# Slot inversion hosted by token phases: one-hot place matrices built four at a time on the Vector engine, with a new inversion and listing schedule

A Trainium2 kernel in raw Bass, reviewed for correctness before it was run.

## The reference

~~~python
import numpy as np
import jax
import jax.numpy as jnp
def _softmax(x, axis=-1):
    return jax.nn.softmax(x, axis=axis)
def _gelu(x):
    return jax.nn.gelu(x, approximate=True)
def _silu(x):
    return jax.nn.silu(x)
def _sigmoid(x):
    return jax.nn.sigmoid(x)
def _layernorm(x, axis=-1, eps=1e-05):
    m = jnp.mean(x, axis=axis, keepdims=True)
    v = jnp.var(x, axis=axis, keepdims=True)
    return (x - m) / jnp.sqrt(v + eps)
def _scatter_add(tgt, idx, src, axis=0):
    return tgt.at[idx].add(src)
def _segment_sum(src, seg, n):
    return jax.ops.segment_sum(src, seg, n)
kernel_name = 'mk_macaron_d1_jaxref_r4_7b093c'
def setup_inputs(seed: int=0):
    np.random.seed(seed)
    _w = jnp.asarray
    def _L0_attn_setup():
        import jax, jax.numpy as jnp
        import numpy as np
        import math
        D_MODEL = 256
        N_HEADS = 16
        HEAD_DIM = D_MODEL // N_HEADS
        CTX_LEN = 256
        POOL_OUT = 64
        def _heads(x):
            B, S, _ = x.shape
            return x.reshape(B, S, N_HEADS, HEAD_DIM)
        def _cross_attn(seq, ctx, Wq, Wk, Wv, Wo):
            B, S, _ = seq.shape
            Q = _heads(seq @ Wq)
            K = _heads(ctx @ Wk)
            V = _heads(ctx @ Wv)
            scale = 1.0 / math.sqrt(HEAD_DIM)
            scores = jnp.einsum('bqhd,bkhd->bhqk', Q, K) * scale
            probs = jax.nn.softmax(scores, axis=-1)
            out = jnp.einsum('bhqk,bkhd->bqhd', probs, V).reshape(B, S, D_MODEL)
            return out @ Wo
        def _causal_self_attn(x, Wq, Wk, Wv, Wo):
            B, S, _ = x.shape
            Q = _heads(x @ Wq)
            K = _heads(x @ Wk)
            V = _heads(x @ Wv)
            scale = 1.0 / math.sqrt(HEAD_DIM)
            scores = jnp.einsum('bqhd,bkhd->bhqk', Q, K) * scale
            causal = jnp.tril(jnp.ones((S, S), dtype=bool))
            scores = jnp.where(causal[None, None], scores, -jnp.inf)
            probs = jax.nn.softmax(scores, axis=-1)
            out = jnp.einsum('bhqk,bkhd->bqhd', probs, V).reshape(B, S, D_MODEL)
            return out @ Wo
        key = jax.random.key(seed)
        ks = jax.random.split(key, 8)
        s = 1.0 / math.sqrt(D_MODEL)
        return {'hidden_states': jax.random.normal(ks[0], (2, 4096, D_MODEL), dtype=jnp.float32), 'Wq': jax.random.normal(ks[1], (D_MODEL, D_MODEL), dtype=jnp.float32) * s, 'Wk': jax.random.normal(ks[2], (D_MODEL, D_MODEL), dtype=jnp.float32) * s, 'Wv': jax.random.normal(ks[3], (D_MODEL, D_MODEL), dtype=jnp.float32) * s, 'Wo': jax.random.normal(ks[4], (D_MODEL, D_MODEL), dtype=jnp.float32) * s, 'W1': jax.random.normal(ks[5], (D_MODEL, D_MODEL // 2), dtype=jnp.float32) * s, 'b1': jnp.zeros((D_MODEL // 2,), dtype=jnp.float32), 'W2': jax.random.normal(ks[6], (D_MODEL // 2, D_MODEL), dtype=jnp.float32) * (1.0 / math.sqrt(D_MODEL // 2)), 'b2': jnp.zeros((D_MODEL,), dtype=jnp.float32)}
    _L0_attn_in = _L0_attn_setup()
    def _L0_ffn_setup():
        import jax, jax.numpy as jnp
        import numpy as np
        DIM = 256
        EXPERT_DIM = 128
        N_EXPERTS = 16
        TOPK = 2
        SHARED_HIDDEN = EXPERT_DIM * TOPK
        B, T = (4, 256)
        def _moe_forward(x, router_w, router_bias, up_proj, gate_proj, down_proj, sh_gate, sh_up, sh_down):
            Bb, Tt, D = x.shape
            flat = x.reshape(Bb * Tt, D)
            N = flat.shape[0]
            logits = flat @ router_w.T
            topk_scores, topk_idx = jax.lax.top_k(logits + router_bias, TOPK)
            topk_scores = jax.nn.softmax(topk_scores, axis=-1)
            combine = jnp.zeros((N, N_EXPERTS), flat.dtype)
            combine = combine.at[jnp.arange(N)[:, None], topk_idx].add(topk_scores)
            up_all = jnp.einsum('nd,kde->nke', flat, up_proj)
            gate_all = jnp.einsum('nd,kde->nke', flat, gate_proj)
            hidden = jax.nn.silu(gate_all) * up_all
            down_all = jnp.einsum('nke,ked->nkd', hidden, down_proj)
            out = jnp.einsum('nk,nkd->nd', combine, down_all)
            sh_hidden = jax.nn.silu(flat @ sh_gate.T) * (flat @ sh_up.T)
            out = out + sh_hidden @ sh_down.T
            return out.reshape(Bb, Tt, D)
        key = jax.random.key(seed)
        ks = jax.random.split(key, 9)
        std = 0.02
        return {'x': jax.random.normal(ks[0], (B, T, DIM), jnp.float32), 'router_w': jax.random.normal(ks[1], (N_EXPERTS, DIM), jnp.float32) * std, 'router_bias': jnp.zeros((N_EXPERTS,), jnp.float32), 'up_proj': jax.random.normal(ks[2], (N_EXPERTS, DIM, EXPERT_DIM), jnp.float32) * std, 'gate_proj': jax.random.normal(ks[3], (N_EXPERTS, DIM, EXPERT_DIM), jnp.float32) * std, 'down_proj': jax.random.normal(ks[4], (N_EXPERTS, EXPERT_DIM, DIM), jnp.float32) * std, 'sh_gate': jax.random.normal(ks[5], (SHARED_HIDDEN, DIM), jnp.float32) * std, 'sh_up': jax.random.normal(ks[6], (SHARED_HIDDEN, DIM), jnp.float32) * std, 'sh_down': jax.random.normal(ks[7], (DIM, SHARED_HIDDEN), jnp.float32) * std}
    _L0_ffn_in = _L0_ffn_setup()
    _d = {'L0_attn_hidden_states': _L0_attn_in['hidden_states'], 'L0_attn_Wq': _L0_attn_in['Wq'], 'L0_attn_Wk': _L0_attn_in['Wk'], 'L0_attn_Wv': _L0_attn_in['Wv'], 'L0_attn_Wo': _L0_attn_in['Wo'], 'L0_attn_W1': _L0_attn_in['W1'], 'L0_attn_b1': _L0_attn_in['b1'], 'L0_attn_W2': _L0_attn_in['W2'], 'L0_attn_b2': _L0_attn_in['b2'], 'L0_ffn_router_w': _L0_ffn_in['router_w'], 'L0_ffn_router_bias': _L0_ffn_in['router_bias'], 'L0_ffn_up_proj': _L0_ffn_in['up_proj'], 'L0_ffn_gate_proj': _L0_ffn_in['gate_proj'], 'L0_ffn_down_proj': _L0_ffn_in['down_proj'], 'L0_ffn_sh_gate': _L0_ffn_in['sh_gate'], 'L0_ffn_sh_up': _L0_ffn_in['sh_up'], 'L0_ffn_sh_down': _L0_ffn_in['sh_down']}
    _x0 = _d['L0_attn_hidden_states']
    _d['L0_attn_hidden_states'] = jax.random.normal(jax.random.fold_in(jax.random.key(seed), 1), (4, 2048, 256), dtype=_x0.dtype)
    del _x0
    return _d
def reference(L0_attn_hidden_states, L0_attn_Wq, L0_attn_Wk, L0_attn_Wv, L0_attn_Wo, L0_attn_W1, L0_attn_b1, L0_attn_W2, L0_attn_b2, L0_ffn_router_w, L0_ffn_router_bias, L0_ffn_up_proj, L0_ffn_gate_proj, L0_ffn_down_proj, L0_ffn_sh_gate, L0_ffn_sh_up, L0_ffn_sh_down):
    def _L0_attn_ref(hidden_states, Wq, Wk, Wv, Wo, W1, b1, W2, b2):
        import jax, jax.numpy as jnp
        import numpy as np
        import math
        D_MODEL = 256
        N_HEADS = 16
        HEAD_DIM = D_MODEL // N_HEADS
        CTX_LEN = 256
        POOL_OUT = 64
        def _heads(x):
            B, S, _ = x.shape
            return x.reshape(B, S, N_HEADS, HEAD_DIM)
        def _cross_attn(seq, ctx, Wq, Wk, Wv, Wo):
            B, S, _ = seq.shape
            Q = _heads(seq @ Wq)
            K = _heads(ctx @ Wk)
            V = _heads(ctx @ Wv)
            scale = 1.0 / math.sqrt(HEAD_DIM)
            scores = jnp.einsum('bqhd,bkhd->bhqk', Q, K) * scale
            probs = jax.nn.softmax(scores, axis=-1)
            out = jnp.einsum('bhqk,bkhd->bqhd', probs, V).reshape(B, S, D_MODEL)
            return out @ Wo
        def _causal_self_attn(x, Wq, Wk, Wv, Wo):
            B, S, _ = x.shape
            Q = _heads(x @ Wq)
            K = _heads(x @ Wk)
            V = _heads(x @ Wv)
            scale = 1.0 / math.sqrt(HEAD_DIM)
            scores = jnp.einsum('bqhd,bkhd->bhqk', Q, K) * scale
            causal = jnp.tril(jnp.ones((S, S), dtype=bool))
            scores = jnp.where(causal[None, None], scores, -jnp.inf)
            probs = jax.nn.softmax(scores, axis=-1)
            out = jnp.einsum('bhqk,bkhd->bqhd', probs, V).reshape(B, S, D_MODEL)
            return out @ Wo
        B, S, D = hidden_states.shape
        initial = hidden_states[:, :CTX_LEN]
        remaining = hidden_states[:, CTX_LEN:]
        comp = jax.nn.relu(initial @ W1 + b1) @ W2 + b2
        comp = comp.reshape(B, POOL_OUT, CTX_LEN // POOL_OUT, D).mean(axis=2)
        remaining_out = _cross_attn(remaining, comp, Wq, Wk, Wv, Wo)
        initial_out = _causal_self_attn(initial, Wq, Wk, Wv, Wo)
        return jnp.concatenate([initial_out, remaining_out], axis=1)
    def _L0_ffn_ref(x, router_w, router_bias, up_proj, gate_proj, down_proj, sh_gate, sh_up, sh_down):
        import jax, jax.numpy as jnp
        import numpy as np
        DIM = 256
        EXPERT_DIM = 128
        N_EXPERTS = 16
        TOPK = 2
        SHARED_HIDDEN = EXPERT_DIM * TOPK
        B, T = (4, 256)
        def _moe_forward(x, router_w, router_bias, up_proj, gate_proj, down_proj, sh_gate, sh_up, sh_down):
            Bb, Tt, D = x.shape
            flat = x.reshape(Bb * Tt, D)
            N = flat.shape[0]
            logits = flat @ router_w.T
            topk_scores, topk_idx = jax.lax.top_k(logits + router_bias, TOPK)
            topk_scores = jax.nn.softmax(topk_scores, axis=-1)
            combine = jnp.zeros((N, N_EXPERTS), flat.dtype)
            combine = combine.at[jnp.arange(N)[:, None], topk_idx].add(topk_scores)
            up_all = jnp.einsum('nd,kde->nke', flat, up_proj)
            gate_all = jnp.einsum('nd,kde->nke', flat, gate_proj)
            hidden = jax.nn.silu(gate_all) * up_all
            down_all = jnp.einsum('nke,ked->nkd', hidden, down_proj)
            out = jnp.einsum('nk,nkd->nd', combine, down_all)
            sh_hidden = jax.nn.silu(flat @ sh_gate.T) * (flat @ sh_up.T)
            out = out + sh_hidden @ sh_down.T
            return out.reshape(Bb, Tt, D)
        return _moe_forward(x, router_w, router_bias, up_proj, gate_proj, down_proj, sh_gate, sh_up, sh_down)
    x = L0_attn_hidden_states
    x = x + 0.5 * _L0_ffn_ref(_layernorm(x, axis=-1), L0_ffn_router_w, L0_ffn_router_bias, L0_ffn_up_proj, L0_ffn_gate_proj, L0_ffn_down_proj, L0_ffn_sh_gate, L0_ffn_sh_up, L0_ffn_sh_down)
    x = x + _L0_attn_ref(_layernorm(x, axis=-1), L0_attn_Wq, L0_attn_Wk, L0_attn_Wv, L0_attn_Wo, L0_attn_W1, L0_attn_b1, L0_attn_W2, L0_attn_b2)
    x = x + 0.5 * _L0_ffn_ref(_layernorm(x, axis=-1), L0_ffn_router_w, L0_ffn_router_bias, L0_ffn_up_proj, L0_ffn_gate_proj, L0_ffn_down_proj, L0_ffn_sh_gate, L0_ffn_sh_up, L0_ffn_sh_down)
    return x
_drawn_inputs = setup_inputs
def setup_inputs(seed=0):
    import zlib
    import numpy as np
    out = dict(_drawn_inputs(seed))
    spreads = {'L0_attn_b1': (0.0, 0.1), 'L0_attn_b2': (0.0, 0.1), 'L0_ffn_router_bias': (0.0, 0.8)}
    factors = {'L0_ffn_router_w': 8.0,
     'L0_ffn_up_proj': 7.934,
     'L0_ffn_gate_proj': 8.0,
     'L0_ffn_down_proj': 7.925,
     'L0_ffn_sh_gate': 3.824,
     'L0_ffn_sh_up': 3.765,
     'L0_ffn_sh_down': 3.765}
    for name, (base, spread) in spreads.items():
        noise = np.random.default_rng([zlib.crc32(name.encode()), seed]).standard_normal(out[name].shape)
        drawn = base * np.exp(spread * noise) if base else spread * noise
        out[name] = jnp.asarray(drawn.astype(out[name].dtype))
    for name, factor in factors.items():
        out[name] = (out[name] * factor).astype(out[name].dtype)
    return out
~~~

## The kernel before

This version passed the check below.

Parts that the change does not touch are left out, as marked.

~~~python
from contextlib import ExitStack
import concourse.bass as bass
from concourse import mybir
F32 = mybir.dt.float32
F32R = mybir.dt.float32r
BF16 = mybir.dt.bfloat16
I32 = mybir.dt.int32
U32 = mybir.dt.uint32
U16 = mybir.dt.uint16
ALU = mybir.AluOpType
ACT = mybir.ActivationFunctionType
AX = mybir.AxisListType
ds = bass.ds
P = 128
B, S, D = 4, 2048, 256
KC = D // P
NE = 16
EH = 128
SH = 256
TB = S // P
PB = TB // 2
PARTS = {0: ((0, 1, 2), (3,)), 1: ((0, 1), (2,), (3,))}
# ... lines 23 to 26 left out
EA = max(sum(part_pairs(p) for p in parts) for parts in PARTS.values())
INVERSE = 2 * TB
BUILT = 8
HOSTED = 24
LARGEST = [max(part_pairs(parts[n]) for parts in PARTS.values() if n < len(parts)) for n in range(3)]
H, HD = 16, 16
CTX = 256
CK = 64
EPS = 1e-5
SCALE = HD ** -0.5
MASKED = -1.0e30
RSQRT_GUESS = float(0x5F3759DF)
NEWTON = 3
ROUND = 12582912.0
LN_STEPS = 8 + 3 * NEWTON
NS = 4
# ... lines 43 to 79 left out
def macaron_kernel(nc, x_in, wq, wk, wv, wo, w1, b1, w2, b2, rw_t, rbias, up, gate, down,
                   shg_t, shu_t, shd_t, out, plan):
    ctx = ExitStack()
    with ctx:
        def sb(name, shape, dt=F32):
            return ctx.enter_context(nc.sbuf_tensor(name, shape, dt))
        def signal(name, per=1, head=4):
            return Signal(ctx.enter_context(nc.semaphore(name)), per, head)
        norm_d = nc.dram_tensor("normalised_by_token", [B * S, D], F32).ap()
        norm_v = norm_d.rearrange("(g t p) d -> g p t d", t=2, p=P)
        ys = [nc.dram_tensor(f"slot_results{i}", [2 * n * P, D], F32).ap() for i, n in enumerate(LARGEST)]
        acc_d = nc.dram_tensor("partial_sums", [B * S, D], F32).ap()
# ... lines 92 to 117 left out
        ones_b = sb("ones_bf16", [P, P], BF16)
        iota_f = sb("iota", [P, P])
        token_f = sb("token_of_batch_plus_one", [P, TB])
        page_start = sb("first_slot_of_page", [P, 1])
        digits = sb("digit_of_page", [P, 32])
        restart = sb("restart", [P, NE, TB])
        ident_b = sb("identity_bf16", [P, P], BF16)
        mask_q = sb("mask_query_key", [P, P], BF16)
# ... lines 126 to 146 left out
        def xa(i):
            return xa_four[:, i % 6] if i % 6 < 4 else (xa_fifth, xa_sixth)[i % 6 - 4]
        pt_packed = flat(pt)
        def exps_of(n):
            s_ = n % SELF_SLOTS
            return pt_packed[:, s_ * 3 * P:(s_ + 1) * 3 * P] if s_ < 5 else \
                flat((work[:, 0], xa_sixth)[s_ - 5])[:, 0:3 * P]
        xt_f = work[:, 0].rearrange("p a b -> p (a b)").rearrange("p (c n) -> p c n", c=KC)
        q_h = sb("queries_high", [P, 2, KC, 2 * P], F32R)
        q_l = sb("queries_low", [P, 2, KC, 2 * P], F32R)
        k_h = sb("keys_high", [P, KC, CTX], F32R)
        k_l = sb("keys_low", [P, KC, CTX], F32R)
        kc_h = sb("compressed_keys_high", [P, KC, 2 * CK], F32R)
        kc_l = sb("compressed_keys_low", [P, KC, 2 * CK], F32R)
# ... lines 161 to 180 left out
        rsq = sb("rsqrt_steps", [P, PB, 2])
        logits = sb("logits", [P, NS, 2, NE])
        cmask = flat(logits[:])[:, 0:P]
        top = sb("top_values", [P, TB, 8])
        topi = sb("top_indices", [P, TB, 8], U32)
        topf = sb("top_indices_float", [P, 2, TB])
        pair_work = xa_four.rearrange("p a b c -> p (a b c)")
        expert_work = pair_work[:, 2 * NE * TB:5 * NE * TB]
        onehot = pair_work[:, 0:2 * NE * TB].rearrange("p (k e t) -> p k e t", k=2, e=NE)
        rank, tot, incl = (expert_work[:, n * NE * TB:(n + 1) * NE * TB].rearrange("p (e t) -> p e t", e=NE) for n in range(3))
        place_one = [(k_h, k_l)[n // 4].rearrange("p a b -> p (a b)")[:, (n % 4) * P:(n % 4 + 1) * P] for n in range(BUILT)]
        page_one = [q_h.rearrange("p a b c -> p (a b c)")[:, n * P:(n + 1) * P] for n in range(BUILT)]
        pagef = sb("page_of_choice", [P, 2, TB])
        placef = sb("place_in_page_of_choice", [P, 2, TB])
        listed_f = sb("rows_of_slots_float", [P, 2 * max(LARGEST)])
        listed = sb("rows_of_slots", [P, 2 * EA], U32)
        listed_w = sb("rows_of_slots_work", [P, 2 * max(LARGEST)])
        owner = sb("expert_of_page", [P, 1])
        passed = sb("experts_before_page", [P, 1])
        beyond = sb("page_beyond_expert", [P, NE])
        picked = sb("picked", [P, NE, TB], BF16)
        fresh = sb("fresh_slots_of_expert", [P, NE])
        fresh_in = sb("fresh_slots_up_to_expert", [P, NE])
        step_up = sb("fresh_page_minus_open_page", [P, NE])
        filled = sb("minus_free_slots_of_expert", [P, NE])
        open_end = sb("end_of_open_page", [P, NE])
        taken = sb("slots_taken", [P, 1])
        slotf = sb("slot_float", [P, 2, TB])
        slot = sb("slot", [P, B, 2, TB], U32)
        wexp = sb("weight_exp", [P, 3, TB])
        wts = sb("weights", [P, B, 2, TB])
        inv = sb("inverted_sums", [P, 2 * 2 * P // 32, 2])
        table = sb("experts_of_four_pairs", [1, EA // 4], I32)
        bank = [ctx.enter_context(nc.psum_tensor(f"bank{i}", [P, 512], F32)) for i in range(8)]
# ... lines 215 to 236 left out
        gu_hid = signal("shared_hidden", 2)
        dn_pe = signal("shared_down_multiplied")
        t_out = signal("token_sums_ready")
        route = signal("route_steps", 1, 0)
        route_pe = signal("ranks_counted", 1, 0)
        words_pe = signal("page_experts_packed", 1, 0)
        route_act = signal("route_exp", 1, 0)
        routed = signal("slots_ready", 1, 0)
        table_ready = signal("expert_table_ready", 1, 0)
        placed = signal("places_ready", 1, 0)
        built = signal("place_and_page_built", 2, 0)
        inverted = signal("slots_inverted", 1, BUILT)
        list_step = signal("rows_of_slots_steps", 3, 0)
        list_ready = signal("rows_of_slots_ready", 1, 0)
        norm_stored = [signal(f"normalised_rows_stored{i}", 16, 0) for i in range(NS)]
        slots_in = [signal(f"slot_rows_in{i}", 32, 0) for i in range(NS)]
        gathered = [signal(f"gathered{i}", 64, 0) for i in range(2)]
        last_in = [signal(f"last_results_in{i}", 64, 0) for i in range(2)]
        last_out = signal("last_rows", 4)
        finals_in = [signal(f"final_results_gathered{i}", 64, 0) for i in range(PB)]
        e_tr = signal("slot_rows_transposed")
        e_high = signal("slot_high_split")
        e_low = signal("slot_low_split")
        e_gu = signal("expert_gate_up_multiplied")
        e_tanh = signal("expert_tanh")
# ... lines 262 to 312 left out
        for n, (kind, layer, b, last) in enumerate(plan):
# ... lines 314 to 318 left out
            if kind == "E":
                ph.update(e=count["E"], r=n, parts=[])
                for part in b:
                    batches = PARTS[layer][part]
                    first = sum(part_pairs(p) for p in PARTS[layer][:part])
                    ph["parts"].append({"n": part, "batches": batches, "pairs": part_pairs(batches), "first": first,
                                        "table": sum(len(PARTS[q]) for q in range(layer)) + part + 1,
                                        "lists": sum(len(PARTS[q]) for q in range(layer)) + part + 1})
                    all_pairs += part_pairs(batches)
                    count["E"] += part_pairs(batches)
# ... lines 329 to 375 left out
        LN_GROUPS = {"T": ((0, 2), (2, PB)), "A": ((0, 1), (1, 2)) + tuple((i, i + 2) for i in range(2, PB, 2))}
# ... lines 377 to 386 left out
        def _(sp):
            for m, w in enumerate((shg_t, shu_t)):
                sp.dma_start(raw[:, m, :, :], w.rearrange("(k p) h -> p k h", p=P)).then_inc(raw_in[m].sem, 16)
            sp.dma_start(rw, rw_t.rearrange("(k p) e -> p k e", p=P)).then_inc(weights_in.sem, 16)
            sp.dma_start(rb[:], rbias.rearrange("(a e) -> a e", a=1).broadcast_to([P, NE])).then_inc(weights_in.sem, 16)
            sp.dma_start(sd[:], shd_t.rearrange("(k p) d -> p k d", p=P)).then_inc(weights_in.sem, 16)
            for dst, src in ((wk_s, wk), (wv_s, wv), (wo_s, wo), (w1_s, w1)):
# ... lines 394 to 526 left out
        def _(gp):
# ... lines 528 to 613 left out
            def gather(ph, a, b):
# ... lines 615 to 623 left out
                if ph["last"] and b == PB:
                    for n in range(PB, PB * len(ph["last"])):
                        last_pair(ph, n)
            def gather_all(ph):
# ... lines 628 to 649 left out
                                                  bass.IndirectOffsetOnAxis(ap=listed[:, page:page + 1], axis=0))\
                                .then_inc(slots_in[i % NS].sem, 16)
                        if ph["last"] and i >= begin and i % 2 == 0:
                            last_pair(ph, (i - begin) // 2)
                    first += part["pairs"]
                if ph["last"]:
                    for n in range((ph["pairs"] - begin) // 2, PB):
                        last_pair(ph, n)
            def build(ph, n):
                g, t, k = ph["r"] * INVERSE + n, n // 2, n % 2
                width = inverse_width(ph)
                gp.wait_ge(inverted.sem, inverted.freed(g, BUILT))
                gp.tensor_scalar(place_one[n % BUILT], iota_f[:], placef[:, k, t:t + 1], None, ALU.is_equal)\
                    .then_inc(built.sem, 1)
                gp.tensor_scalar(page_one[n % BUILT][:, 0:width], iota_f[:, 0:width], pagef[:, k, t:t + 1],
                                 token_f[:, t:t + 1], ALU.is_equal, ALU.mult).then_inc(built.sem, 1)
            for ph in phases:
                if ph["opens"] and ph["kind"] != "A":
                    if ph["kind"] == "E":
                        slot_rows(ph)
                    gather(ph["opens"], 0, 2)
                if ph["kind"] == "T" and ph["hosts"]:
                    gp.wait_ge(placed.sem, ph["hosts"]["r"] + 1)
                    for n in range(INVERSE):
                        build(ph["hosts"], n)
                elif ph["kind"] == "E" and not ph["opens"]:
                    slot_rows(ph)
                elif ph["kind"] == "A":
# ... lines 678 to 683 left out
        def _(act):
# ... lines 685 to 705 left out
            def tokens(ph):
# ... lines 707 to 712 left out
                for sig in sums_stored:
                    act.wait_ge(sig.sem, 8 * ph["combined"])
                if not ph["chained"] and not ph["joined"]:
                    apply(ph, 0)
                    apply(ph, 1)
                for i in range(PB + 1):
                    if i < PB and not (i == 0 and (ph["chained"] or ph["joined"])):
                        high(ph, i)
                    if i == PB and ph["next"]:
                        high(ph["next"], 0)
                    if i:
                        tanh(i - 1)
                    if i + 2 < PB:
                        apply(ph, i + 2)
                    if i >= PB - 1 and ph["next"]:
                        apply(ph["next"], i - PB + 1)
                if ph["opens"]:
                    act.wait_ge(dn_pe.sem, dn_pe.done(ph["t"] + PB - 2))
# ... lines 731 to 776 left out
            def attention(ph):
# ... lines 778 to 801 left out
                def context():
# ... lines 803 to 807 left out
                    act.wait_ge(s_kv.sem, s_kv.done(b, 1))
                    act.activation(flat(k_h[:]), bank[2][:], ACT.Copy).then_inc(s_kh.sem, 1)
                    act.wait_ge(s_h.sem, s_h.done(b))
                    act.activation(hc[:], bank[7][:, 0:CTX], ACT.Relu, bias=b1_s[:, 0:1]).then_inc(s_hc.sem, 1)
# ... lines 812 to 872 left out
        def _(dve):
# ... lines 874 to 898 left out
            def tokens(ph):
# ... lines 900 to 905 left out
                def bias(i, s):
                    g = ph["t"] + i
                    dve.wait_ge(logits_dve.sem, logits_dve.done(g))
                    dve.tensor_tensor(logits[:, s], logits[:, s], rb[:].unsqueeze(1).broadcast_to([P, 2, NE]), ALU.add)                        .then_inc(chosen.sem, 1)
                def choose(i, s):
                    g = ph["t"] + i
# ... lines 912 to 929 left out
                def weight_differences():
                    dve.wait_ge(chosen.sem, chosen.done(ph["t"] + PB - 1, 3))
                    dve.tensor_tensor(wexp[:, 0, :], top[:, :, 1], top[:, :, 0], ALU.subtract).then_inc(route.sem, 1)
                hosted = route_slots(ph["hosts"], bank[1 if ph["chained"] else 5]) if ph["hosts"] else None
                listed_late = phases[ph["n"] - 1]["hosts"] if ph["chained"] else None
                if not ph["chained"] and not ph["joined"]:
                    rows_statistics(ph, 0)
                    rows_statistics(ph, 1)
# ... lines 938 to 940 left out
                for i in range(PB + 2):
                    if i < PB and not (i == 0 and (ph["chained"] or ph["joined"])):
                        low(ph, i)
                    if i == PB + 1 and ph["next"]:
                        low(ph["next"], 0)
                    if ph["chained"]:
                        if i == 0:
                            next(hosted)
                        if i == 2:
                            next(hosted)
                    else:
                        if i == 0 and not ph["joined"]:
                            for n in range(5, PB):
                                rows_statistics(ph, n)
                            layer_norm(ph, 2)
                        if hosted and i < ROUTE_CHUNKS:
                            next(hosted)
                    if 1 <= i <= PB:
                        evacuate_logits(i - 1, (i - 1) % NS)
                        hidden(i - 1, (i - 1) % NS)
                        bias(i - 1, (i - 1) % NS)
                    if i >= 2:
                        sums(i - 2, (i - 2) % NS)
                    if 1 <= i <= PB:
                        choose(i - 1, (i - 1) % NS)
                    if ph["chained"] or ph["joined"]:
                        if i in (1, 2):
                            rows_statistics(ph, 2 + 2 * i)
                            rows_statistics(ph, 3 + 2 * i)
                        if i == 2:
                            layer_norm(ph, 4)
                    if ph["opens"] and i >= PB - 1:
                        attention_head(ph["opens"], i - PB + 1)
                    if ph["chained"]:
                        if i == 3:
                            next(hosted)
                            if listed_late:
                                list_slots(listed_late)
                        if i == (4 if ph["next"] else 3) or i == 5:
                            next(hosted)
                    if ph["next"]:
                        if i == PB - 2:
                            rows_statistics(ph["next"], 0)
                            rows_statistics(ph["next"], 1)
                            layer_norm(ph["next"], 0)
                        if i == PB:
                            weight_differences()
                            rows_statistics(ph["next"], 2)
                            rows_statistics(ph["next"], 3)
                        if i == PB + 1:
                            layer_norm(ph["next"], 2)
                if not ph["next"]:
                    if hosted:
                        list_slots(ph["hosts"])
                    weight_differences()
                dve.drain().then_inc(phase_done["dve"].sem, 1)
            def statistics(x, i):
                for t in range(2):
                    dve.bn_stats(bst[:, i, t, :], x[:, t, :]).then_inc(ln_stats.sem, 1)
            def layer_norm(ph, i):
                g = ln_group(ph, i)
                k = slice(*groups_of(ph)[g - ph["ln_groups"]])
                even, odd = bst[:, k, :, 0:3], bst[:, k, :, 3:6]
                def small(n, ins):
                    ins.then_inc(ln_small.sem, 1)
                def after(n):
# ... lines 1007 to 1032 left out
            def route_slots(ph, counted):
                n = [ROUTE_D]
                def step(ins):
                    n[0] += 1
                    ins.then_inc(route.sem, 1)
                    return n[0]
                def after(k):
                    dve.wait_ge(route.sem, ph["route"] + k)
                def spread(a):
                    return a.unsqueeze(2).broadcast_to([P, NE, TB])
                dve.wait_ge(chosen.sem, chosen.done(ph["t"] + PB - 1))
                a = step(dve.tensor_copy(topf[:].rearrange("p k t -> p t k"), topi[:, :, 0:2]))
                after(a)
                for k in range(2):
                    a = step(dve.tensor_tensor(onehot[:, k], iota_f[:, 0:NE].unsqueeze(2).broadcast_to([P, NE, TB]),
                                               topf[:, k, :].unsqueeze(1).broadcast_to([P, NE, TB]), ALU.is_equal))
                after(a)
                a = step(dve.tensor_tensor(flat(picked[:]), flat(onehot[:, 0]), flat(onehot[:, 1]), ALU.add))
# ... lines 1051 to 1058 left out
                dve.wait_ge(route_pe.sem, ph["r"] + 1)
                before, totals = counted[:, 0:NE * TB], counted[:, NE * TB:2 * NE * TB]
                a = step(dve.tensor_copy(flat(tot[:]), totals))
                after(a)
# ... lines 1063 to 1068 left out
                step(dve.tensor_tensor(flat(rank[:]), flat(rank[:]), flat(incl[:]), ALU.add))
                a = step(dve.tensor_scalar(fresh[:], incl[:, :, TB - 1], (P - 1) / 2, 1.0 / P, ALU.add, ALU.mult))
                after(a)
                a = step(dve.tensor_scalar(fresh[:], fresh[:], ROUND, None, ALU.add))
# ... lines 1073 to 1076 left out
                a = step(dve.tensor_tensor_scan(fresh_in[:], ones_f[:, 0:NE], fresh[:], taken[:, 0:1], ALU.mult, ALU.add))
                step(dve.tensor_tensor(filled[:], incl[:, :, TB - 1], fresh[:], ALU.subtract))
                after(a)
                a = step(dve.tensor_tensor(step_up[:], fresh_in[:], fresh[:], ALU.subtract))
# ... lines 1081 to 1102 left out
                after(a)
                dve.scalar_tensor_tensor(placef[:], pagef[:], -float(P), slotf[:], ALU.mult, ALU.add).then_inc(placed.sem, 1)
                yield
                a = step(dve.tensor_scalar(beyond[:], fresh_in[:], page_start[:, 0:1], None, ALU.is_le))
# ... lines 1107 to 1124 left out
                a = step(dve.scalar_tensor_tensor(wts[:, ph["b"], 1, :], wexp[:, 1, :], 0.5, wexp[:, 2, :],
                                                  ALU.mult, ALU.mult))
                assert n[0] == ROUTE + ROUTE_RESET * ph["start"]
                yield
            def build(ph, n):
                g, t, k = ph["r"] * INVERSE + n, n // 2, n % 2
                width = inverse_width(ph)
                dve.wait_ge(placed.sem, ph["r"] + 1)
                dve.wait_ge(inverted.sem, inverted.freed(g, BUILT))
                dve.tensor_scalar(place_one[n % BUILT], iota_f[:], placef[:, k, t:t + 1], None, ALU.is_equal)                    .then_inc(built.sem, 1)
                dve.tensor_scalar(page_one[n % BUILT][:, 0:width], iota_f[:, 0:width], pagef[:, k, t:t + 1],
                                  token_f[:, t:t + 1], ALU.is_equal, ALU.mult).then_inc(built.sem, 1)
            def list_slots(ph):
                r, width = ph["r"], inverse_width(ph)
                found = bank[5][:, NE * TB:NE * TB + width]
                dve.wait_ge(inverted.sem, inverted.done(r * INVERSE + INVERSE - 1))
                if ph["end"]:
                    dve.wait_ge(words_pe.sem, ph["table"] + 1)
                dve.tensor_scalar(listed_w[:, 0:width], found, 0.0, float(ph["b"] * S - 1), ALU.is_gt, ALU.mult)                    .then_inc(list_step.sem, 1)
                dve.tensor_tensor(listed_f[:, 0:width], found, listed_f[:, 0:width], ALU.add).then_inc(list_step.sem, 1)
                dve.wait_ge(list_step.sem, list_step.done(r, 2))
                dve.tensor_tensor(listed_f[:, 0:width], listed_f[:, 0:width], listed_w[:, 0:width], ALU.add)                    .then_inc(list_step.sem, 1)
                if ph["end"]:
                    pairs, first = part_pairs(PARTS[ph["layer"]][ph["part"]]), ph["first"]
                    dve.wait_ge(list_step.sem, list_step.done(r, 3))
# ... lines 1150 to 1152 left out
            def experts(ph):
# ... lines 1154 to 1171 left out
                def sum_two(j):
                    for s in range(2):
                        last_sum(ph, 2 * j + s, s)
                host, between = ph["hosts"], None
                hosted = route_slots(host, bank[5]) if host else None
                def between(i):
                    if i < ROUTE_CHUNKS:
                        next(hosted)
                    for n in range(3 * (i - ROUTE_CHUNKS), 3 * (i - ROUTE_CHUNKS) + 3):
                        if 0 <= n < INVERSE:
                            build(host, n)
                    if i == LISTED_AT:
                        list_slots(host)
                begun = HOSTED if host else NS
                summed = PB // 2 if ph["last"] else 0
                def tail(i):
                    if ph["opens"] and -2 <= i <= 0:
                        attention_head(ph["opens"], i + 2)
                bodies = (ph["pairs"] - begun) // NS - summed - (ph["opens"] is not None)
                spans = [(bodies, None, None), (summed, sum_two, None)]
                steps(dve, ph["pairs"], [(0, low), (1, hidden), (2, turned)], spans=spans, head=begun,
# ... lines 1193 to 1218 left out
            def attention(ph):
# ... lines 1220 to 1242 left out
                def norm(i):
# ... lines 1244 to 1254 left out
                    dve.transpose(flat(xt_f).rearrange("p (b m r) -> p b m r", m=2, r=HD),
                                  inv[:].unsqueeze(3).broadcast_to([P, 2 * 2 * P // 32, 2, HD])).then_inc(a_den.sem, 1)
                    dve.wait_ge(a_den.sem, a_den.done(a))
                    dve.tensor_tensor(flat(xt_f), bank[6][:], flat(xt_f), ALU.mult).then_inc(a_norm.sem, 1)
# ... lines 1259 to 1264 left out
                def context(b):
# ... lines 1266 to 1272 left out
                    for m in range(2):
                        dve.scalar_tensor_tensor(flat(q_l[:, m]), bank[1][:], parity[:, m:m + 1],
                                                 flat(q_h[:, m]).bitcast(F32), ALU.mult, ALU.subtract)\
                            .then_inc(a_ql.sem, 1)
# ... lines 1277 to 1334 left out
            for ph in phases:
                if not ph["chained"]:
                    fence(dve, "dve", ph["n"])
                {"T": tokens, "E": experts, "C": combine, "A": attention}[ph["kind"]](ph)
# ... lines 1339 to 1341 left out
        def _(pe):
            for sig in (inverted, tr_pe, logits_pe, gu_pe, dn_pe, e_tr, e_gu, e_htr, e_dn, a_tr, a_q, a_mtr,
                        a_wo, x_sm, x_st, x_pv, s_kv, s_h, s_cp, s_ckv, s_sm, s_st, s_pv):
                pe.sem_inc(sig.sem, sig.head * sig.per)
            pe.wait_ge(gp_step.sem, GP_STEPS)
            pe.wait_ge(consts.sem, 1)
            def turned(out_, in_):
                return pe.transpose(out_, in_, ident[:])
            def turn_pair(src, b, last_sem):
                for k in range(KC):
                    for t in range(2):
                        m = turned(bank[b][:, (2 * k + t) * P:(2 * k + t + 1) * P], src(t, k))
                m.then_inc(last_sem, 1)
            def three(out_, lh, ll, rh, rl, first, last):
                pe.matmul(out_, lh, rh, start=first, stop=False)
                pe.matmul(out_, lh, rl, start=False, stop=False)
                return pe.matmul(out_, ll, rh, start=False, stop=last)
            def ranks(ph, into):
                pe.wait_ge(route.sem, ph["route"] + ROUTE_PICKED)
                pe.matmul(into[:, 0:NE * TB], below[:], flat(picked[:]), start=True, stop=True)
                pe.matmul(into[:, NE * TB:2 * NE * TB], ones_b[:], flat(picked[:]), start=True, stop=True)\
                    .then_inc(route_pe.sem, 1)
            def invert(ph, a, b):
                width = inverse_width(ph)
                for n in range(a, b):
                    pe.wait_ge(built.sem, built.done(ph["r"] * INVERSE + n))
                    pe.matmul(bank[5][:, NE * TB:NE * TB + width], place_one[n % BUILT], page_one[n % BUILT][:, 0:width],
                              start=n == 0, stop=n == INVERSE - 1).then_inc(inverted.sem, 1)
                if b == INVERSE and ph["end"]:
                    pe.wait_ge(route.sem, ph["route"] + ROUTE_OWNED + ROUTE_RESET * ph["start"])
                    pe.matmul(bank[5][0:1, WORDS:WORDS + 32], owner[:], digits[:], start=True, stop=True)\
                        .then_inc(words_pe.sem, 1)
            def token_turn(ph, i):
                g, k = ph["t"] + i, i % 2
                pe.wait_ge(ln_rows.sem, ln_rows.done(ph["ln"] + i))
                pe.wait_ge(tr_low.sem, tr_low.freed(g, 2))
                if i == 3 and ph["chained"]:
                    r = ph["hosts"]
                    pe.wait_ge(route.sem, r["route"] + ROUTE_PICKED + ROUTE_RESET * r["start"] + 2)
                turn_pair(lambda t, c: xn[:, i % NS, t, c * P:(c + 1) * P], k, tr_pe.sem)
# ... lines 1382 to 1404 left out
            def tokens(ph):
                turn = token_turn
                def down_(i, s):
# ... lines 1408 to 1414 left out
                    m.then_inc(dn_pe.sem, 1)
                listed_late = phases[ph["n"] - 1]["hosts"] if ph["chained"] else None
                inverted_by = INVERTED_BY if not ph["chained"] else INVERTED_CHAINED if ph["next"] else INVERTED_LAST
                for i in range(PB + 2):
                    if i < PB and not (i == 0 and ph["chained"] or i < 2 and ph["joined"]):
                        turn(ph, i)
                    if i == PB and ph["next"]:
                        turn(ph["next"], 0)
                    if i == 2 and ph["chained"]:
                        pe.wait_ge(tr_low.sem, tr_low.done(ph["t"] + 1))
                        ranks(ph["hosts"], bank[1])
                    if 1 <= i <= PB and not (i == 1 and ph["joined"]):
                        token_gate_up(ph, i - 1)
                    if i >= 2:
                        down_(i - 2, (i - 2) % NS)
                    if i == PB + 1 and ph["opens"]:
                        rows_turned(ph["opens"], 0)
                    if listed_late and i < 4:
                        invert(listed_late, INVERTED_LATE[i], INVERTED_LATE[i + 1])
                    if ph["hosts"]:
                        if i == 1 and not ph["chained"]:
                            ranks(ph["hosts"], bank[5])
                        if i >= 4:
                            invert(ph["hosts"], inverted_by[i - 4], inverted_by[i - 3])
                pe.drain().then_inc(phase_done["pe"].sem, 1)
            def experts(ph):
                pe.wait_ge(table_ready.sem, ph["parts"][0]["table"])
                if ph["layer"] == 0:
                    pe.wait_ge(raw_split.sem, raw_split.done(NE + 1))
                    pe.wait_ge(weights_in.sem, 16 * 4)
                words = pe.alloc_register(f"words{ph['n']}")
                known = {}
                def keep():
                    known["old"] = known["new"] = pe.snap(words, min_val=0, max_val=2 ** 31 - 1)
                def recall(i, s):
                    if s == 0 and not (isinstance(i, int) and i == 0):
                        keep()
                def look_up(i, s):
# ... lines 1453 to 1455 left out
                def experts_of(s, lag):
                    word = known["old" if s > (s + lag) % NS else "new"]
                    return [(word >> 4 * (2 * s + t)) & (NE - 1) for t in range(2)]
                def turn(i, s):
                    g, k = ph["e"] + i, s % 2
# ... lines 1461 to 1485 left out
                    pe.wait_ge(e_out.sem, e_out.freed(g, 2))
                    for t, e in enumerate(experts_of(s, 3)):
                        m = pe.matmul(bank[6 + k][:, t * D:(t + 1) * D], ht[:, k, t * P:(t + 1) * P],
                                      ed[:, ds(e, 1), :].rearrange("p a d -> p (a d)"), start=True, stop=True)
                    m.then_inc(e_dn.sem, 1)
                def part_ready(part):
                    return lambda: pe.wait_ge(table_ready.sem, part["table"])
                def between(i):
                    if i == 1:
                        ranks(ph["hosts"], bank[5])
                    n = 3 * (i - ROUTE_CHUNKS - 2)
                    if 0 <= n < INVERSE:
                        invert(ph["hosts"], n, min(n + 3, INVERSE))
                begun = HOSTED if ph["hosts"] else NS
                head, spans = begun, []
                for part in ph["parts"]:
                    spans.append(((part["pairs"] - head) // NS, None, part_ready(part)))
                    head = max(0, head - part["pairs"])
                steps(pe, ph["pairs"], [(0, recall), (0, turn), (1, gate_up), (0, look_up), (2, turn_hidden), (3, down_)],
                      spans=spans, end=keep, head=begun, between=between if ph["hosts"] else None)
                if ph["opens"]:
                    rows_turned(ph["opens"], 0)
            def attention(ph):
                if ph["a"] == 0:
                    pe.wait_ge(attn_in.sem, 16 * 8)
# ... lines 1511 to 1632 left out
            def self_scores_turned(ph, b):
# ... lines 1634 to 1641 left out
                def score(w):
# ... lines 1643 to 1654 left out
                    for g in range(4):
                        diagonal = bank[2 + g][:].rearrange("p (t k) -> p t k", t=2)[:, :, 0:P]
                        pe.matmul(diagonal, ident_b[:], mask_k[:].unsqueeze(1).broadcast_to([P, 2, P]),
                                  start=False, stop=True).then_inc(s_st.sem, 1)
                def value(w):
# ... lines 1660 to 1694 left out
            def scores_turned(ph, i):
                for c in range(2):
                    cols = slice(c * 2 * P, (c + 1) * 2 * P)
                    for n, (k_, q_) in enumerate(((kc_h, q_h), (kc_h, q_l), (kc_l, q_h))):
                        for g in range(4):
                            pe.matmul(bank[2 + g][:, cols], k_[group[g], c, :], q_[group[g], i % 2, c, :],
# ... lines 1701 to 1720 left out
            for ph in phases:
                if not ph["chained"]:
                    fence(pe, "pe", ph["n"])
                {"T": tokens, "E": experts, "C": lambda ph: None, "A": attention}[ph["kind"]](ph)
                if ph["kind"] != "T":
                    pe.drain().then_inc(phase_done["pe"].sem, 1)
def flat(a):
    n = len(a.shape)
    if n == 2:
        return a
    names = " ".join("abcd"[:n - 1])
    return a.rearrange(f"p {names} -> p ({names})")
ROUTE_D = 1
ROUTE_PICKED = 5
ROUTE_OWNED = ROUTE_PICKED + 28
ROUTE_RESET = 5
ROUTE = ROUTE_OWNED + 7
ROUTE_CHUNKS = 5
LISTED_AT = 18
WORDS = NE * TB + P
INVERTED_BY = (0, 4, 8, 13, 18, 25, 32)
INVERTED_CHAINED = (0, 0, 3, 8, 13, 18, 18)
INVERTED_LATE = (18, 18, 23, 28, 32)
INVERTED_LAST = (0, 0, 4, 9, 14, 20, 32)
GP_STEPS = 39
SELF_SLOTS = 7
def make_plan():
    plan = [("T", 0, b, ()) for b in range(B)] + [("E", 0, (0, 1), ())]
    for b in range(B - 1):
        plan += [("A", 0, b, ()), ("T", 1, b, ())]
    return plan + [("E", 1, (0,), ()), ("A", 0, B - 1, (0, 1)), ("T", 1, B - 1, ()), ("E", 1, (1, 2), (2,)),
                   ("C", 1, B - 1, ())]
PLAN = make_plan()
_INS = ["L0_attn_hidden_states", "L0_attn_Wq", "L0_attn_Wk", "L0_attn_Wv", "L0_attn_Wo", "L0_attn_W1", "L0_attn_b1",
        "L0_attn_W2", "L0_attn_b2", "L0_ffn_router_w", "L0_ffn_router_bias", "L0_ffn_up_proj", "L0_ffn_gate_proj",
        "L0_ffn_down_proj", "L0_ffn_sh_gate", "L0_ffn_sh_up", "L0_ffn_sh_down"]
_TURNED = {"L0_ffn_router_w", "L0_ffn_sh_gate", "L0_ffn_sh_up", "L0_ffn_sh_down"}
def kernel(**inputs):
# ... lines 1759 to 1763 left out
    for name in _INS:
        a = _np.ascontiguousarray(inputs[name].T if name in _TURNED else inputs[name])
        arrays[f"in_{name}"] = a
        args.append(nc.dram_tensor(f"in_{name}", a.shape, mybir.dt.from_np(a.dtype), kind="ExternalInput").ap())
    out = nc.dram_tensor("out", inputs[_INS[0]].shape, F32, kind="ExternalOutput").ap()
    macaron_kernel(nc, *args, out, PLAN)
    r = _run(nc, [arrays], core_ids=[0])
    return r.results[0]["out"]
~~~

## The change

While a token phase hosts the routing of an earlier batch, the slot-to-token inversion needs 32 one-hot place matrices and 32 page matrices. The change takes the place matrices off GpSimd: the Vector engine builds four with one `tensor_tensor`, into four 512-column buffers over `k_h`, `k_l` and the two halves of `q_l`, counted by a new semaphore `places`. GpSimd keeps only the page matrices, so the inversion can finish one trip earlier. The tables `INVERTED_BY` and `INVERTED_LAST` are moved forward to match, and `list_slots` runs inside the loop at `i == PB` instead of after it.

~~~diff
--- before.py
+++ after.py
@@ -189,8 +189,13 @@
         onehot = pair_work[:, 0:2 * NE * TB].rearrange("p (k e t) -> p k e t", k=2, e=NE)
         rank, tot, incl = (expert_work[:, n * NE * TB:(n + 1) * NE * TB].rearrange("p (e t) -> p e t", e=NE) for n in range(3))
         place_one = [(k_h, k_l)[n // 4].rearrange("p a b -> p (a b)")[:, (n % 4) * P:(n % 4 + 1) * P] for n in range(BUILT)]
         page_one = [q_h.rearrange("p a b c -> p (a b c)")[:, n * P:(n + 1) * P] for n in range(BUILT)]
+        place_four = [flat(k_h[:]), flat(k_l[:])] + [flat(q_l[:, m]) for m in range(2)]
+        def place_of(ph, n, hosted_by):
+            if hosted_by == "E":
+                return place_one[n % BUILT]
+            return place_four[n // 4 % len(place_four)][:, n % 4 * P:(n % 4 + 1) * P]
         pagef = sb("page_of_choice", [P, 2, TB])
         placef = sb("place_in_page_of_choice", [P, 2, TB])
         listed_f = sb("rows_of_slots_float", [P, 2 * max(LARGEST)])
         listed = sb("rows_of_slots", [P, 2 * EA], U32)
@@ -245,8 +250,9 @@
         table_ready = signal("expert_table_ready", 1, 0)
         placed = signal("places_ready", 1, 0)
         built = signal("place_and_page_built", 2, 0)
         inverted = signal("slots_inverted", 1, BUILT)
+        places = signal("four_places_built", 1, 0)
         list_step = signal("rows_of_slots_steps", 3, 0)
         list_ready = signal("rows_of_slots_ready", 1, 0)
         norm_stored = [signal(f"normalised_rows_stored{i}", 16, 0) for i in range(NS)]
         slots_in = [signal(f"slot_rows_in{i}", 32, 0) for i in range(NS)]
@@ -658,12 +664,10 @@
             def build(ph, n):
                 g, t, k = ph["r"] * INVERSE + n, n // 2, n % 2
                 width = inverse_width(ph)
                 gp.wait_ge(inverted.sem, inverted.freed(g, BUILT))
-                gp.tensor_scalar(place_one[n % BUILT], iota_f[:], placef[:, k, t:t + 1], None, ALU.is_equal)\
-                    .then_inc(built.sem, 1)
                 gp.tensor_scalar(page_one[n % BUILT][:, 0:width], iota_f[:, 0:width], pagef[:, k, t:t + 1],
-                                 token_f[:, t:t + 1], ALU.is_equal, ALU.mult).then_inc(built.sem, 1)
+                                 token_f[:, t:t + 1], ALU.is_equal, ALU.mult).then_inc(built.sem, 2)
             for ph in phases:
                 if ph["opens"] and ph["kind"] != "A":
                     if ph["kind"] == "E":
                         slot_rows(ph)
@@ -954,8 +958,11 @@
                                 rows_statistics(ph, n)
                             layer_norm(ph, 2)
                         if hosted and i < ROUTE_CHUNKS:
                             next(hosted)
+                        if hosted:
+                            for j in PLACES_AT.get(i, ()):
+                                build_places(ph["hosts"], j)
                     if 1 <= i <= PB:
                         evacuate_logits(i - 1, (i - 1) % NS)
                         hidden(i - 1, (i - 1) % NS)
                         bias(i - 1, (i - 1) % NS)
@@ -968,8 +975,10 @@
                             rows_statistics(ph, 2 + 2 * i)
                             rows_statistics(ph, 3 + 2 * i)
                         if i == 2:
                             layer_norm(ph, 4)
+                    if i == PB and hosted and not ph["next"]:
+                        list_slots(ph["hosts"])
                     if ph["opens"] and i >= PB - 1:
                         attention_head(ph["opens"], i - PB + 1)
                     if ph["chained"]:
                         if i == 3:
@@ -977,8 +986,10 @@
                             if listed_late:
                                 list_slots(listed_late)
                         if i == (4 if ph["next"] else 3) or i == 5:
                             next(hosted)
+                        for j in (PLACES_LATE if ph["next"] else PLACES_LAST).get(i, ()):
+                            build_places(ph["hosts"], j)
                     if ph["next"]:
                         if i == PB - 2:
                             rows_statistics(ph["next"], 0)
                             rows_statistics(ph["next"], 1)
@@ -989,10 +1000,8 @@
                             rows_statistics(ph["next"], 3)
                         if i == PB + 1:
                             layer_norm(ph["next"], 2)
                 if not ph["next"]:
-                    if hosted:
-                        list_slots(ph["hosts"])
                     weight_differences()
                 dve.drain().then_inc(phase_done["dve"].sem, 1)
             def statistics(x, i):
                 for t in range(2):
@@ -1133,8 +1142,16 @@
                 dve.wait_ge(inverted.sem, inverted.freed(g, BUILT))
                 dve.tensor_scalar(place_one[n % BUILT], iota_f[:], placef[:, k, t:t + 1], None, ALU.is_equal)                    .then_inc(built.sem, 1)
                 dve.tensor_scalar(page_one[n % BUILT][:, 0:width], iota_f[:, 0:width], pagef[:, k, t:t + 1],
                                   token_f[:, t:t + 1], ALU.is_equal, ALU.mult).then_inc(built.sem, 1)
+            def build_places(ph, j):
+                r, n = ph["r"], len(place_four)
+                dve.wait_ge(placed.sem, r + 1)
+                dve.wait_ge(inverted.sem, inverted.done(r * INVERSE + 4 * (j - n) + 3 if j >= n else r * INVERSE - 1))
+                of_four = placef[:, :, 2 * j:2 * j + 2].rearrange("p k t -> p t k").unsqueeze(3)
+                dve.tensor_tensor(place_four[j % n].rearrange("p (t k c) -> p t k c", t=2, k=2),
+                                  iota_f[:].unsqueeze(1).unsqueeze(1).broadcast_to([P, 2, 2, P]),
+                                  of_four.broadcast_to([P, 2, 2, P]), ALU.is_equal).then_inc(places.sem, 1)
             def list_slots(ph):
                 r, width = ph["r"], inverse_width(ph)
                 found = bank[5][:, NE * TB:NE * TB + width]
                 dve.wait_ge(inverted.sem, inverted.done(r * INVERSE + INVERSE - 1))
@@ -1360,13 +1377,15 @@
                 pe.wait_ge(route.sem, ph["route"] + ROUTE_PICKED)
                 pe.matmul(into[:, 0:NE * TB], below[:], flat(picked[:]), start=True, stop=True)
                 pe.matmul(into[:, NE * TB:2 * NE * TB], ones_b[:], flat(picked[:]), start=True, stop=True)\
                     .then_inc(route_pe.sem, 1)
-            def invert(ph, a, b):
+            def invert(ph, a, b, hosted_by):
                 width = inverse_width(ph)
                 for n in range(a, b):
                     pe.wait_ge(built.sem, built.done(ph["r"] * INVERSE + n))
-                    pe.matmul(bank[5][:, NE * TB:NE * TB + width], place_one[n % BUILT], page_one[n % BUILT][:, 0:width],
+                    if hosted_by == "T":
+                        pe.wait_ge(places.sem, (ph["r"] - (ph["r"] > 3)) * (INVERSE // 4) + n // 4 + 1)
+                    pe.matmul(bank[5][:, NE * TB:NE * TB + width], place_of(ph, n, hosted_by), page_one[n % BUILT][:, 0:width],
                               start=n == 0, stop=n == INVERSE - 1).then_inc(inverted.sem, 1)
                 if b == INVERSE and ph["end"]:
                     pe.wait_ge(route.sem, ph["route"] + ROUTE_OWNED + ROUTE_RESET * ph["start"])
                     pe.matmul(bank[5][0:1, WORDS:WORDS + 32], owner[:], digits[:], start=True, stop=True)\
@@ -1429,14 +1448,14 @@
                         down_(i - 2, (i - 2) % NS)
                     if i == PB + 1 and ph["opens"]:
                         rows_turned(ph["opens"], 0)
                     if listed_late and i < 4:
-                        invert(listed_late, INVERTED_LATE[i], INVERTED_LATE[i + 1])
+                        invert(listed_late, INVERTED_LATE[i], INVERTED_LATE[i + 1], "T")
                     if ph["hosts"]:
                         if i == 1 and not ph["chained"]:
                             ranks(ph["hosts"], bank[5])
                         if i >= 4:
-                            invert(ph["hosts"], inverted_by[i - 4], inverted_by[i - 3])
+                            invert(ph["hosts"], inverted_by[i - 4], inverted_by[i - 3], "T")
                 pe.drain().then_inc(phase_done["pe"].sem, 1)
             def experts(ph):
                 pe.wait_ge(table_ready.sem, ph["parts"][0]["table"])
                 if ph["layer"] == 0:
@@ -1494,9 +1513,9 @@
                     if i == 1:
                         ranks(ph["hosts"], bank[5])
                     n = 3 * (i - ROUTE_CHUNKS - 2)
                     if 0 <= n < INVERSE:
-                        invert(ph["hosts"], n, min(n + 3, INVERSE))
+                        invert(ph["hosts"], n, min(n + 3, INVERSE), "E")
                 begun = HOSTED if ph["hosts"] else NS
                 head, spans = begun, []
                 for part in ph["parts"]:
                     spans.append(((part["pairs"] - head) // NS, None, part_ready(part)))
@@ -1737,12 +1756,15 @@
 ROUTE = ROUTE_OWNED + 7
 ROUTE_CHUNKS = 5
 LISTED_AT = 18
 WORDS = NE * TB + P
-INVERTED_BY = (0, 4, 8, 13, 18, 25, 32)
+INVERTED_BY = (0, 4, 12, 20, 28, 32, 32)
 INVERTED_CHAINED = (0, 0, 3, 8, 13, 18, 18)
 INVERTED_LATE = (18, 18, 23, 28, 32)
-INVERTED_LAST = (0, 0, 4, 9, 14, 20, 32)
+INVERTED_LAST = (0, 4, 12, 20, 28, 32, 32)
+PLACES_AT = {4: (0, 1), 5: (2, 3), 6: (4, 5), 7: (6, 7)}
+PLACES_LAST = {3: (0, 1), 4: (2, 3), 5: (4, 5), 6: (6, 7)}
+PLACES_LATE = {5: (0, 1), 6: (2, 3), 7: (4, 5), 8: (6, 7)}
 GP_STEPS = 39
 SELF_SLOTS = 7
 def make_plan():
     plan = [("T", 0, b, ()) for b in range(B)] + [("E", 0, (0, 1), ())]
~~~

## The check

The check is the build for the chip, then a run in the instruction-level simulator with its race detector on. The run must end, and the outputs must be finite and agree with the reference within bounds. The ways it can end:

A. it passes
B. a data race: two accesses to the same memory (SBUF, PSUM or DRAM) that nothing orders, a PSUM bank conflict among them
C. a semaphore race: a wait that different increments can meet, or an increment or clear that is not ordered with a wait and can change what the wait sees
D. deadlock or hang: instructions wait on each other for ever, whether the build finds the cycle, the simulator stops, or the run times out
E. NaN or inf turns up in an output or on the way
F. wrong values: finite, but they differ from the reference by more than the check allows
G. a read of memory that was never written or still holds another tile's data, or an access out of bounds
H. the build refuses the kernel: no space, an operand or instruction that the hardware rules do not allow, or a check of the builder such as low-precision accumulation
I. the chip stops the program with an error

## The review, before the run

**Layout of the four places.** `place_four[j]` is split as `(t k c)` with t=2, k=2, so column block `n % 4 = 2*t + k`. This matches `t, k = n // 2, n % 2`. `of_four` has three free dimensions, and both inputs and the output have shape [P,2,2,128]. `is_equal` gives the same 0/1 as before, and DVE already writes F32R elsewhere. Safe.

**Counts of `places`.** There are eight increments per T-hosted route. Routes 3 and 7 appear to be hosted by E, so `(r - (r > 3)) * 8 + n // 4 + 1` starts at 1, 9, 17, 25, 33, 41 for r = 0, 1, 2, 4, 5, 6. Safe.

**Count of `built`.** GpSimd now adds 2 in one step and E still adds 1+1, so each n is worth 2 either way. Safe.

**Reuse of place buffers.**
- For j < 4 the build waits for the whole previous route. For j ≥ 4 it waits for n = 4(j-4)+3, the last reader of that buffer.
- The E path reuses `k_h`/`k_l` behind `inverted.freed(g, BUILT)`, which covers the older readers (n ≤ 23 of route 2).
- `q_l` belongs to attention in the code shown, and unchained phases begin with a fence. An alias in the omitted lines cannot be excluded.

**Deadlock.**
- Unchained: DVE trip 6 (j=4,5) needs n=3 and n=7, from PE trips 4 and 5. DVE trip 7 (j=6,7) needs n=11 and n=15, from PE trips 5 and 6. PE trip 7 needs j ≤ 6 and trip 8 needs j=7. No cycle.
- `PLACES_LAST`: j=7 at trip 6 needs n=15, from PE trip 6, which uses places up to j=4, built at DVE trip 5. No cycle.
- `PLACES_LATE`: j=7 at trip 8 needs n=15, from PE trip 8, which needs j=4 from trip 7. No cycle.

**Inversion table against the tail of `invert`.** This place deserves the least trust.
- The tokens loop calls `invert(ph["hosts"], inverted_by[i - 4], inverted_by[i - 3], "T")` for i = 4..9.
- Both new tables end `..., 28, 32, 32`. Trip 8 calls `invert(28, 32)` and trip 9 calls `invert(32, 32)`.
- The second call has an empty matmul loop, but `if b == INVERSE and ph["end"]:` is still true. The words matmul into `bank[5][0:1, WORDS:WORDS+32]` is issued again and `words_pe` is incremented again.
- The old tables reached 32 only in their last entry, so this block ran once.

It affects T-hosted routes that end a part: r=2 (`INVERTED_LAST`), and r=5 and r=6 (`INVERTED_BY`).

First consequence, in the last token phase of layer 0:
- DVE runs `list_slots` at trip 8. It waits for `inverted` and `words_pe >= table + 1`, which is 1 for r=2, then reads `found` from bank 5. The packed words are presumably read in the omitted lines that follow.
- The second words matmul comes in PE trip 9. Before it PE waits only for things such as `hidden(7)`, which DVE issues before `list_slots`.
- Nothing orders that write with DVE's reads. It hits the same bank and partitions 0–31, and also the words themselves.

Second consequence: `words_pe` runs ahead.
- It stands at 2 after r=2, so the wait for r=3 (≥ 2) passes before r=3's words matmul is issued.
- r=3 brings it to 3, so r=5's wait (≥ 3) is also already met.
- `list_slots` then waits only for inversion 31, while PE issues the words matmul directly behind it into the bank being read. Wrong expert words are possible too.

The Trainium skill's "PSUM — Partial Sum Buffer" page says that a TensorE write and a VectorE access to one bank and quadrant must be kept apart, even at disjoint columns.

All `words_pe` increments come from PE in order, so this is not a wait that rival increments can meet. The repeated matmul writes the same numbers, and the unordered access is reported before any wrong value.

**Listing earlier.** Chunk 5 of the routing is over by trip 5, and `inverted` 31 comes from PE trip 8, which needs nothing DVE issues after the listing. This move is safe without the second words matmul.

A 7%, B 82%, C 3%, D 3%, E 0%, F 3%, G 1%, H 1%, I 0%.

Forecast: B.

## The result

The version failed with a data race.

~~~text
PsumBankConflict: PSUM bank conflict (core 0): DVE READ(bank5) and the earlier PE WRITE(bank5) both use PSUM bank 5, partitions 0-31, and nothing orders them: the earlier instruction is PE instruction #1384 and engine DVE is only synchronized with PE instructions through #1379. Two engines may not access one 2048-byte PSUM bank within the same 32-partition quadrant at the same time, reads included and whether or not their bytes overlap (here partitions 0-0 on PE and 0-127 on DVE): the bank is one single-ported RAM per partition and the hardware does not arbitrate. On trn2 the NEFF runs to completion and NRT reports TRAINIUM_NC_ERROR_TYPE_PSUM_COLLISION (NRT_EXEC_COMPLETED_WITH_ERR, code 1004), a colliding read can return corrupted data and a colliding Activation or DVE write is mostly dropped; measured for every pairing of a PE write, an Activation read or write and a DVE read or write in one block, clean across quadrants and across banks. Order the two with a semaphore wait, or put them on different banks. (neuron-cc's scheduler fences such pairs, in a pass concourse does not run; Tile serializes the accesses to each PSUM bank.)
Prior Instruction I-14039 :  PE Matmult wait:S[route_steps]>=118 out=[dt.float32@bank5_set+384:[[512, 1], [1, 32]]] in=[dt.float32@digit_of_page_set:[[32, 128], [1, 32]], dt.float32@expert_of_page_set:[[1, 128], [1, 1]]] start_tensor_calc=True stop_tensor_calc=True tile_size=(128, 32) tile_position=(0, 0)  update:S[page_experts_packed]++1
Current Instruction I-7391 : DVE TensorScalarPtr wait:S[page_experts_packed]>=1 out=[dt.float32@rows_of_slots_work_set:[[112, 128], [1, 112]]] in=[dt.float32@bank5_set+256:[[512, 128], [1, 112]], 0, 4095] op0=AluOpType.is_gt reverse0=False op1=AluOpType.mult reverse1=False apply_transpose=False is_tensor_scalar_addr=False is_scalar_tensor_tensor=False is_tensor_tensor_scan=False negate_second_output=False  update:S[rows_of_slots_steps]++1
~~~

## The repair

A later version passed the same check. Against the failing version:

~~~diff
--- before.py
+++ after.py
@@ -1380,19 +1380,19 @@
                     .then_inc(route_pe.sem, 1)
             def invert(ph, a, b, hosted_by):
                 width = inverse_width(ph)
                 for n in range(a, b):
                     pe.wait_ge(built.sem, built.done(ph["r"] * INVERSE + n))
                     if hosted_by == "T":
                         pe.wait_ge(places.sem, (ph["r"] - (ph["r"] > 3)) * (INVERSE // 4) + n // 4 + 1)
                     pe.matmul(bank[5][:, NE * TB:NE * TB + width], place_of(ph, n, hosted_by), page_one[n % BUILT][:, 0:width],
                               start=n == 0, stop=n == INVERSE - 1).then_inc(inverted.sem, 1)
-                if b == INVERSE and ph["end"]:
+                if a < b == INVERSE and ph["end"]:
                     pe.wait_ge(route.sem, ph["route"] + ROUTE_OWNED + ROUTE_RESET * ph["start"])
                     pe.matmul(bank[5][0:1, WORDS:WORDS + 32], owner[:], digits[:], start=True, stop=True)\
                         .then_inc(words_pe.sem, 1)
             def token_turn(ph, i):
                 g, k = ph["t"] + i, i % 2
                 pe.wait_ge(ln_rows.sem, ln_rows.done(ph["ln"] + i))
                 pe.wait_ge(tr_low.sem, tr_low.freed(g, 2))
                 if i == 3 and ph["chained"]:
                     r = ph["hosts"]
~~~

## Why

**The fault.** The new schedules reach 32 one trip before the end of the loop:

`INVERTED_BY = (0, 4, 12, 20, 28, 32, 32)`
`INVERTED_LAST = (0, 4, 12, 20, 28, 32, 32)`

The loop in `tokens` calls `invert(ph["hosts"], inverted_by[i - 4], inverted_by[i - 3], "T")` for i = 4 to 9. Trip 8 is `invert(28, 32)` and trip 9 is `invert(32, 32)`. The trip-9 call has an empty `for n in range(a, b)`, but the block after it tests only the upper end: `if b == INVERSE and ph["end"]:`. So trip 9 issues the words matmul into `bank[5][0:1, WORDS:WORDS + 32]` a second time and increments `words_pe` again. The old tables ended in `25, 32` and `20, 32`, so the block ran once.

**Which code the message names.**
- `WORDS` is 16·16 + 128 = 384, the `bank5_set+384` of the PE write. Its update is `page_experts_packed`, which is `words_pe`.
- The DVE read at `bank5_set+256` is `found`, in the first instruction of `list_slots`. The scalar 4095 is `ph["b"] * S - 1` with b = 2. The wait `page_experts_packed>=1` is `ph["table"] + 1` with table 0. This is route r = 2, batch 2, which ends the first part of layer 0.
- The PE wait of 118 fits too. Route 0 takes `ROUTE` 40 plus `ROUTE_RESET` 5, route 1 takes 40, and `ROUTE_OWNED` is 33, which gives 45 + 40 + 33 = 118.

**Why nothing orders the two.** `words_pe` starts with head 0, and no earlier route ends a part. The first words matmul alone therefore raises it to 1, and DVE's wait for 1 orders that matmul before the read. The unordered write must be the repeat. DVE is synchronised with PE through #1379 and the write is #1384, so it lies a few instructions later. That fits down-projection matmuls standing between the two, but the lines of `down_` are left out.

In the other direction, DVE issues `hidden(7)` in trip 8 before `list_slots` in the same trip, and no PE wait shown before the repeat refers to the listing. PE could thus write bank 5 while the listing read it. Both accesses touch the quadrant of partitions 0–31, so disjoint columns do not help.

**The repair.** Its only changed line is `if a < b == INVERSE and ph["end"]:`. An empty call now does nothing, so each ending route gets one words matmul and one increment. This is a cure: the surplus write is gone, and `words_pe >= table + 1` again means the matmul of that very part.

**What has nothing to do with it.** The later version passed with these still in place: the four place buffers, `build_places`, the `places` count, GpSimd's single increment of 2, the three `PLACES_` tables, and `list_slots` moved into trip 8. The early listing did not create the fault. At its old place it would also have waited only for `words_pe >= 1`, which does not cover the repeat (not run).

**What is not settled.** The surplus increment also leaves `words_pe` one too high for r = 3 and r = 5, and by the code the repeats for r = 5 and r = 6 would add one each. By the counts, the listing for r = 3 could then pass its wait before its own words matmul. The run stopped earlier, so this is not run. It is also not shown whether any value would have come out wrong, since the repeat appears to write the same numbers.

## On a chip

It can do harm: the Trainium skill's "PSUM — Partial Sum Buffer" page says that a TensorE write overlapping a VectorE read in one bank and quadrant raises a collision error (status 1004), and that the read mostly returns wrong data. Here the read feeds the row lists of the experts. Whether the two accesses overlap in time on a chip is not shown; the code only leaves it open.

## The review in hindsight

The review was right in letter and cause. The deciding step was to evaluate the new tables call by call, down to the last one: "Trip 8 calls `invert(28, 32)` and trip 9 calls `invert(32, 32)`." It then looked past the empty loop to the block that tests only `b`.

It also checked the wait value against the increments: `words_pe >= table + 1` is 1 for r = 2, so only the first words matmul is covered. The tool's `page_experts_packed>=1`, the offset 384 and the scalar 4095 agree with the route and bank it named.

It also judged that "This move is safe without the second words matmul". The passing version, which keeps the early listing, bears this out. Its second consequence, the early waits of r = 3 and r = 5, follows from the counts but was not reached by the run.

## What to carry to other kernels

When a schedule table is changed so that its final value appears twice, evaluate every call it produces, the empty ones included, and look for code after the inner loop that tests only the end bound. Such a tail runs once per call that meets its test, so if it is meant to run once, check that an empty call cannot meet that test. Count the semaphore increments of the tail against its waits: a wait for the first increment orders nothing that a repeat does later, and in PSUM a repeat of the same values can still conflict with another engine's unordered read of that bank and quadrant.
